# A change to a kernel

A Trainium2 kernel in raw Bass. Each change is traced through the code before it is run; then its result is given, and at the end why.

## The inputs

From the reference program:

~~~python
kernel_name = 'mk_prb_d1_jaxref_r4_9d34b8'
_drawn_inputs = setup_inputs
def setup_inputs(seed: int=0):
    np.random.seed(seed)
    _w = jnp.asarray
    def _L0_attn_setup():
        import jax, jax.numpy as jnp
        import numpy as np
        B, L, C, H, W = (4, 1024, 256, 16, 128)
        D = C // H
        STRIDE = W // 2
        def _local_attention(x, w_qkv, b_qkv, w_out, b_out):
            b, l, c = x.shape
            pad = -l % W
            x = jnp.pad(x, ((0, 0), (0, pad), (0, 0)))
            lp = l + pad
            qkv = (x @ w_qkv + b_qkv).reshape(b, lp, 3, H, D).transpose(2, 0, 3, 1, 4)
            q, k, v = (qkv[0], qkv[1], qkv[2])
            nw = (lp - W) // STRIDE + 1
            idx = jnp.arange(nw)[:, None] * STRIDE + jnp.arange(W)[None, :]
            qw = q[:, :, idx, :]
            kw = k[:, :, idx, :]
            vw = v[:, :, idx, :]
            scores = jnp.einsum('bhnqd,bhnkd->bhnqk', qw, kw) / jnp.sqrt(jnp.float32(D))
            probs = jax.nn.softmax(scores, axis=-1)
            ow = jnp.einsum('bhnqk,bhnkd->bhnqd', probs, vw)
            o = ow.transpose(0, 2, 3, 1, 4).reshape(b, nw * W, c)
            o = o @ w_out + b_out
            return o[:, :l, :]
        key = jax.random.key(seed)
        k0, k1, k2 = jax.random.split(key, 3)
        s = 0.02
        return {'x': jax.random.normal(k0, (B, L, C), jnp.float32), 'w_qkv': jax.random.normal(k1, (C, 3 * C), jnp.float32) * s, 'b_qkv': jnp.zeros((3 * C,), jnp.float32), 'w_out': jax.random.normal(k2, (C, C), jnp.float32) * s, 'b_out': jnp.zeros((C,), jnp.float32)}
    _L0_attn_in = _L0_attn_setup()
    def _L0_ffn_setup():
        import jax, jax.numpy as jnp
        import numpy as np
        TOP_K = 2
        key = jax.random.key(seed)
        k1, k2, k3, k4 = jax.random.split(key, 4)
        B, T, D, H, E = (2, 512, 256, 512, 8)
        x = jax.random.normal(k1, (B, T, D), dtype=jnp.float32)
        w12 = jax.random.normal(k2, (E, 2 * H, D), dtype=jnp.float32) * D ** (-0.5)
        w3 = jax.random.normal(k3, (E, D, H), dtype=jnp.float32) * H ** (-0.5)
        gate_w = jax.random.normal(k4, (E, D), dtype=jnp.float32) * D ** (-0.5)
        return {'x': x, 'w12': w12, 'w3': w3, 'gate_w': gate_w}
    _L0_ffn_in = _L0_ffn_setup()
    _d = {'L0_attn_x': _L0_attn_in['x'], 'L0_attn_w_qkv': _L0_attn_in['w_qkv'], 'L0_attn_b_qkv': _L0_attn_in['b_qkv'], 'L0_attn_w_out': _L0_attn_in['w_out'], 'L0_attn_b_out': _L0_attn_in['b_out'], 'L0_ffn_w12': _L0_ffn_in['w12'], 'L0_ffn_w3': _L0_ffn_in['w3'], 'L0_ffn_gate_w': _L0_ffn_in['gate_w']}
    _x0 = _d['L0_attn_x']
    _d['L0_attn_x'] = jax.random.normal(jax.random.fold_in(jax.random.key(seed), 1), (8, 512, 256), dtype=_x0.dtype)
    del _x0
    return _d
def setup_inputs(seed=0):
    import zlib
    import numpy as np
    out = dict(_drawn_inputs(seed))
    spreads = {'L0_attn_b_qkv': (0.0, 0.285), 'L0_attn_b_out': (0.0, 0.1)}
    factors = {'L0_attn_w_qkv': 7.014}
    for name, (base, spread) in spreads.items():
        noise = np.random.default_rng([zlib.crc32(name.encode()), seed]).standard_normal(out[name].shape)
        drawn = base * np.exp(spread * noise) if base else spread * noise
        out[name] = jnp.asarray(drawn.astype(out[name].dtype))
    for name, factor in factors.items():
        out[name] = (out[name] * factor).astype(out[name].dtype)
    return out
~~~

## The kernel

This version passes the check below. Parts that the changes do not touch are left out, as marked.

~~~python
# ... lines 1 to 4 stand in the diff
BF16 = mybir.dt.bfloat16
F32R = mybir.dt.float32r
I32 = mybir.dt.int32
U32 = mybir.dt.uint32
ALU = mybir.AluOpType
ACT = mybir.ActivationFunctionType
AX_X = mybir.AxisListType.X
P = 128
B, L, D = 8, 512, 256
NC_D = D // P
TB = L // P
NT = B * TB
H, HD = 16, 16
WIN, STRIDE = 128, 64
NWIN = L // WIN
SPAN = STRIDE * (NWIN - 1) + WIN
HH = H // 2
UNITS = 2 * NWIN
HQ = HH // 2
SCALE = float(HD) ** -0.5
E, FH = 8, 512
FC = FH // P
SLOT_TILES = (2 * B * L + E * (P - 1)) // P
XS_TILES = SLOT_TILES + 1
# ... lines 29 to 34 stand in the diff
EPS = 1e-5
BANK = 512
FAR = -3.0e38
ROUND = 1.5 * 2.0 ** 23
Q_LEVELS = (0, 0, 1, 0, 2, 1)
# ... lines 40 to 45 stand in the diff
class Count:
    def __init__(self, start=0, per=0):
        self.base, self.n, self.per = start, 0, per
    def add(self, k=1):
        self.n += k
        return self.base + self.n
    def now(self, less=0):
        return self.base + (self.n - less)
@contextmanager
def loop(eng, times, *counts):
    starts = [c.now() for c in counts]
    with eng.Fori(0, times) as i:
        for c, s in zip(counts, starts):
            c.base, c.n = i * c.per + s, 0
        yield i
        for c in counts:
            assert c.n == c.per, (c.n, c.per)
    for c, s in zip(counts, starts):
        c.base, c.n = s + times * c.per, 0
# ... lines 65 to 67 left out
def layer(nc, x, wqkv, bqk, bv, wout, bout, gate, wexp, out):
    with ExitStack() as ctx:
# ... lines 70 to 74 left out
        def sem(name):
            return ctx.enter_context(nc.semaphore(name))
        xn_dram = nc.dram_tensor("xn_scratch", (B * L, D), F32, kind="Internal").ap()
        ys_dram = nc.dram_tensor("ys_scratch", (DUMP_ROW + SLOT_TILES * P, D), F32, kind="Internal").ap()
        pd_dram = nc.dram_tensor("parts_scratch", (B, NPART, 2, H, HD, SPAN), BF16, kind="Internal").ap()
        xt_dram = nc.dram_tensor("xt_scratch", (B, P, NC_D, SPAN), F32, kind="Internal").ap()
        rows_dram = nc.dram_tensor("rows_scratch", (EXTRA * L, D), F32, kind="Internal").ap()
        WS = shared("WS", [P, 2, 2, 2, NC_D, FH], F32R)
        XN = sb("XN", [P, NT, D])
        WALL = sb("WALL", [P, E * WE])
        QS = sb("QS", [STK, 2, H, SPAN], BF16)
        KS = sb("KS", [STK, 2, H, SPAN], BF16)
        XTS = shared("XTS", [P, 2, 2, NC_D, P], F32R)
        WORK = sb("WORK", [P, 4928])
# ... lines 89 to 105 left out
        EJ = sb("EJ", [1, XS_TILES], I32)
        nq = 4 * SPAN // 2
        PARTS = WORK[:, 0:NPART * nq].bitcast(BF16).rearrange("p (l k t) -> p l k t", l=NPART, k=4)
        at = NPART * nq
# ... lines 110 to 115 left out
        at = 0
# ... lines 117 to 125 left out
        at = NPART * nq + 3 * SPAN + 2 * BANK
        HID = work(2 * FH).rearrange("p (b n) -> p b n", b=2)
        YS = (OSB[:].rearrange("p h d -> p (h d)"), OTS[:].rearrange("p c n -> p (c n)"))
        at = 0
        def temp(n, dt=F32):
            nonlocal at
            at += n
# ... lines 133 to 139 stand in the diff
        BEFORE = temp(P)
        ONES = temp(P)
        STAT = temp(NT * 6).rearrange("p (t s) -> p t s", s=6)
        MEAN, VAR, DIF, STD, RS, TMP = (temp(NT) for _ in range(6))
# ... lines 144 to 151 stand in the diff
        NTL, INCT, BASE = (temp(E) for _ in range(3))
        ONE8 = temp(E)
# ... lines 154 to 161 stand in the diff
        n = E + NT + XS_TILES
        LANE = CF[:, n:n + P]
        KTI = CF[:, n + P:n + P + KT]
        LANE_OWN = CF[:, n + P + KT:n + P + KT + 1]
# ... lines 166 to 176 stand in the diff
        PS = ctx.enter_context(nc.psum_tensor("PS", [P, 8 * BANK], F32))
        def bank(k, n=1):
            return PS[:, k * BANK:(k + n) * BANK]
        S_BANKS = bank(0, 2)
        ST_BANK = (bank(2), bank(3))
        O_BANK, T_BANK, W_BANK, R_BANK = bank(4), bank(5), bank(6), bank(7)
        TOK_BANK = (bank(5), bank(6))
        FIRST_BANK = (bank(2), bank(3), bank(4), bank(7))
        FIRST_STEP = NT // 4
# ... lines 186 to 192 stand in the diff
        consts_made = sem("consts_made")
        var_ready = sem("var_ready")
# ... lines 195 to 201 stand in the diff
        xt_out = sem("xt_out")
        xnt_in = sem("xnt_in")
        bv_ready, bv_full = sem("bv_ready"), sem("bv_full")
# ... lines 205 to 211 left out
        tiles_ready = sem("tiles_ready")
        places_made, tags_made = sem("places_made"), sem("tags_made")
        map_full, map_taken, map_done = sem("map_full"), sem("map_taken"), sem("map_done")
        t_full, t_free = sem("t_full"), sem("t_free")
        w_full, w_free = sem("w_full"), sem("w_free")
        s_full, s_free = sem("s_full"), sem("s_free")
        mh_ready = sem("mh_ready")
        st_full, probs_ready = sem("st_full"), sem("probs_ready")
        o_full, o_free = sem("o_full"), sem("o_free")
        r_full, r_free = sem("r_full"), sem("r_free")
# ... lines 222 to 228 stand in the diff
        xs_in = [sem("xs_in0"), sem("xs_in1")]
        xt_full, xt_high, xt_free = sem("xt_full"), sem("xt_high"), sem("xt_free")
# ... lines 231 to 238 left out
        rest_in = [sem("rest_in0"), sem("rest_in1")]
        extra_in = [sem("extra_in0"), sem("extra_in1")]
# ... lines 241 to 245 left out
        def pair_counts():
            return dict(T=Count(0, 2 * (UNITS + NWIN)), W=Count(0, 2 * 8), S=Count(0, 2 * UNITS),
                        ST=Count(0, 4 * UNITS), O=Count(0, 2 * NWIN), R=Count(0, 2 * NWIN),
                        NB=Count(0, 2), QK=Count(0, 8))
        CONSTS = 22
        PAIR_STEPS = 2 * (UNITS + NWIN + 4 + 3 * NWIN)
        def weights_of(eng, j, half):
            at = eng.value_load(EJ[0:1, bass.ds(j, 1)], min_val=0, max_val=E - 1) * WE
            return WALL[:, bass.ds(at, 2 * NC_D * FH)].rearrange("p (c h n) -> p c h n", c=NC_D, h=2)[:, :, half, :]
        def low_part(eng, j, k, half):
            weights = weights_of(eng, j, half)
            eng.wait_ge(high_ready[half], j + 1)
            eng.tensor_tensor(out=WS[:, 1 - k, half, 1], in0=weights, in1=WS[:, 1 - k, half, 0].bitcast(F32),
                              op=ALU.subtract).then_inc(low_ready[half], 1)
        @block.sync
        def _(sp):
            xv = x.rearrange("(t p) d -> p t d", p=P)
            for g in range(4):
                sp.dma_start(XN[:, 8 * g:8 * g + 8, :], xv[:, 8 * g:8 * g + 8, :]).then_inc(x_in[g], 16)
            nv = xn_dram.rearrange("(t p) d -> p t d", p=P)
            for g in range(4):
# ... lines 267 to 292 stand in the diff
                    sp.wait_ge(w_full, b * 8)
                sp.dma_start(XNT, xt_dram[bass.ds(b + 1, 1)].rearrange("o p c t -> (o p) c t")).then_inc(xnt_in, 16)
            sp.wait_ge(xt_out, 16 * (B - 1))
            load_tokens(0, True)
# ... lines 297 to 311 stand in the diff
                sp.dma_start(ov[:, t, :], XN[:, t, :]).then_inc(out_done, 16)
            for b in range(EXTRA):
                begin(b, b % 2)
                load_tokens(b + 1)
                sp.wait_ge(r_free, (b + 1) * NWIN + 1)
# ... lines 317 to 338 stand in the diff
                sp.dma_start(ov[:, k * TB:(k + 1) * TB, :], XR[:, k * TB:(k + 1) * TB, :]).then_inc(out_done, 16)
            send(LAST)
            sp.wait_ge(out_done, 16 * B)
        @block.gpsimd
        def _(pool):
# ... lines 344 to 381 left out
            def link(ins):
                ins.then_inc(pool_step, 1)
                pool.wait_ge(pool_step, step.add())
# ... lines 385 to 395 left out
            link(pool.tensor_scalar(out=TILE, in0=slots, scalar1=1.0 / P, scalar2=-(P - 1) / (2.0 * P),
                                    op0=ALU.mult, op1=ALU.add))
            link(pool.tensor_scalar(out=TILE, in0=TILE, scalar1=ROUND, scalar2=None, op0=ALU.add, op1=ALU.bypass))
            link(pool.tensor_scalar(out=TILE, in0=TILE, scalar1=-ROUND, scalar2=None, op0=ALU.add, op1=ALU.bypass))
            pool.sem_inc(tiles_ready, 1)
            link(pool.tensor_scalar(out=TMPS, in0=TILE, scalar1=-float(P), scalar2=None, op0=ALU.mult, op1=ALU.bypass))
# ... lines 402 to 412 stand in the diff
            def scatter(j):
                pool.indirect_dma_start(ys_dram, bass.IndirectOffsetOnAxis(SIDX[:, j:j + 1], 0),
                                        YS[j % 2], None).then_inc(y_out[j % 2], 16)
            pool.wait_ge(map_done, 1)
            pool.wait_ge(parts_out, (EXTRA + 1) * PARTS_OUT)
# ... lines 418 to 429 left out
            pool.sem_inc(y_stored, 1)
        @block.scalar
        def _(act):
            c = pair_counts()
            act.dma_start(GW, gate).then_inc(gate_in, 16)
# ... lines 435 to 439 left out
            act.sem_inc(probs_ready, 2)
            act.sem_inc(ht_free, 1)
# ... lines 442 to 444 left out
            def take_part(blk, bk, full, n):
                if blk == 0:
                    wait_some(act, parts_out, c["NB"].now() * PARTS_OUT)
                    c["NB"].add()
# ... lines 449 to 473 stand in the diff
            def exps(u, q):
                act.wait_ge(st_full, c["ST"].add())
                act.activation(PT[:, 2 * (u % 2) + q, :], ST_BANK[q], ACT.Exp, scale=SCALE).then_inc(probs_ready, 1)
            def take_turned():
# ... lines 478 to 489 stand in the diff
                        exps(u, 1)
                    if not (last and u == UNITS - 1):
# ... lines 492 to 498 stand in the diff
                        exps(u + 1, 0)
# ... lines 500 to 510 stand in the diff
                take_turned()
                if not last:
                    exps(0, 1)
            exps(0, 0)
            exps(0, 1)
            for stage in range(2):
                if stage == 0:
# ... lines 518 to 527 stand in the diff
                    weights = weights_of(act, j, half)
                    if used is not None:
                        act.wait_ge((h1_full, h2_full)[half], used)
# ... lines 531 to 537 stand in the diff
                act.wait_ge(probs_ready, c["ST"].now() + 2)
                def take_tanh(j, k):
                    act.wait_ge(h1_full, j + 1)
                    act.activation(HID[:, k, :], bank(2 * k), ACT.Tanh, scale=0.5).then_inc(tanh_ready, 1)
                def take_ht(j):
                    act.wait_ge(ht_full, j + 1)
                    act.activation(HTS, bank(6).rearrange("p (c n) -> p c n", c=FC), ACT.Copy).then_inc(ht_free, 1)
# ... lines 545 to 548 left out
                def take_y(j, k, stored):
                    act.wait_ge(y_full, j + 1)
                    wait_some(act, y_out[k], 16 * stored)
                    act.activation(YS[k], bank(7)[:, 0:D], ACT.Copy).then_inc(ys_ready, 1)
                take_xt(0, 0)
                take_xt(1, 1)
                act.wait_ge(rows_out, 16 * EXTRA)
# ... lines 556 to 575 left out
                act.wait_ge(high_ready[1], XS_TILES)
                act.sem_inc(phase_done, 1)
                act.wait_ge(phase_done, 3)
        @block.vector
        def _(dve):
            c = pair_counts()
            step = Count(0, 0)
            def link(ins):
                ins.then_inc(dve_step, 1)
                dve.wait_ge(dve_step, step.add())
            def tt(o, a, b, op):
                return dve.tensor_tensor(out=o, in0=a, in1=b, op=op)
            def ts(o, a, s1, s2, op0, op1):
                return dve.tensor_scalar(out=o, in0=a, scalar1=s1, scalar2=s2, op0=op0, op1=op1)
            def red(o, a, op, **kw):
                return dve.tensor_reduce(out=o, in_=a, axis=AX_X, op=op, **kw)
            def wide(v, n=E):
                return v.unsqueeze(2).to_broadcast([P, v.shape[1], n])
            for s in (o_free, r_free, w_free, ys_ready):
                dve.sem_inc(s, 1)
            dve.sem_inc(g_done, 2)
            dve.sem_inc(hid_done, 2)
            dve.sem_inc(xt_free, 2)
            def variance(g):
                lo, hi = 8 * g, 8 * g + 8
                dve.wait_ge(x_in[g], 16)
                for t in range(lo, hi):
                    dve.bn_stats(out=STAT[:, t, :], in_=XN[:, t, :]).then_inc(dve_step, 1)
                    step.add()
                dve.wait_ge(dve_step, step.now())
# ... lines 606 to 608 left out
                tt(tmp, ve, vo, ALU.add).then_inc(dve_step, 1)
                step.add()
                tt(mean, me, mo, ALU.add).then_inc(dve_step, 1)
                step.add()
                link(tt(dif, me, mo, ALU.subtract))
                ts(mean, mean, 0.5, None, ALU.mult, ALU.bypass).then_inc(dve_step, 1)
# ... lines 615 to 618 left out
                dve.sem_inc(var_ready, 1)
# ... lines 620 to 636 left out
            dve.wait_ge(consts_made, CONSTS)
            link(dve.tensor_copy(REV, CF[:, 0:E]))
# ... lines 639 to 648 stand in the diff
                if first:
                    link(rest)
                else:
                    rest.then_inc(w_free, 1)
                    dve.wait_ge(w_free, c["W"].now() + 1)
                link(dve.tensor_copy(PARTS[:, 1, blk, :], REST))
                tt(PARTS[:, 2, blk, :], REST, PARTS[:, 1, blk, :], ALU.subtract).then_inc(parts_ready, 1)
            def take_values(n):
                dve.wait_ge(w_full, c["W"].add())
                dve.tensor_copy(VW[:, n, :, 0:HD], W_BANK[:, 0:D].rearrange("p (h d) -> p h d", d=HD)
                                ).then_inc(w_free, 1)
            def route(half):
                ts_ = slice(half * HALF, (half + 1) * HALF)
                def top(scores, most, one_hot):
                    link(red(most, scores, ALU.max))
                    link(tt(EQ[:, ts_, :], scores, wide(most), ALU.is_equal))
                    link(tt(KEY[:, ts_, :], EQ[:, ts_, :], REV.unsqueeze(1).to_broadcast([P, HALF, E]), ALU.mult))
# ... lines 666 to 680 stand in the diff
            for n in range(0, NWIN, 2):
                dve.tensor_copy(VW[:, n:n + 2, :, 0:HD], TOK_BANK[n // 2].rearrange("p (n h d) -> p n h d", n=2, d=HD)
# ... lines 683 to 691 left out
            dve.sem_inc(ranks_taken, 1)
            dve.sem_inc(early_done, 1)
# ... lines 694 to 700 left out
            def take_max():
                wait_some(dve, mh_ready, c["S"].now())
                dve.wait_ge(s_full, c["S"].add())
                red(MNEG[:], S_BANKS.rearrange("p (h k) -> p h k", k=WIN), ALU.max, negate=True).then_inc(s_free, 1)
                dve.wait_ge(s_free, c["S"].now())
                link(dve.tensor_copy(MH[:, 0:HH], MNEG[:]))
                tt(MH[:, HH:2 * HH], MNEG[:], MH[:, 0:HH], ALU.subtract).then_inc(mh_ready, 1)
            def take_negm(k):
                dve.wait_ge(t_full, c["T"].add())
# ... lines 710 to 719 left out
            dve.sem_inc(bases_ready, 1)
# ... lines 721 to 724 left out
            dve.sem_inc(temps_done, 1)
            def norm():
                dve.wait_ge(o_free, c["O"].now() + 1)
# ... lines 728 to 740 left out
            def project(rest, b, n):
                if rest is not None:
# ... lines 743 to 746 left out
                    tt(row(b * TB + n), R_BANK[:, 0:D], total, ALU.add).then_inc(r_free, 1)
                else:
                    dve.wait_ge(r_full, c["R"].add())
                    tt(row(b * TB + n), R_BANK[:, 0:D], BOUT[:], ALU.add).then_inc(r_free, 1)
            def extra(t):
                dve.wait_ge(extra_in[t // TB], 64)
                total = XR[:, t, :]
                link(tt(total, total, XN[:, t, :], ALU.add))
# ... lines 755 to 767 stand in the diff
                dve.sem_inc(map_taken, 1)
                hi, lo = MAP[:, 0, :], MAP[:, 1, :]
                link(dve.scalar_tensor_tensor(out=MA, in0=hi, scalar=float(P), in1=lo, op0=ALU.mult, op1=ALU.add))
                link(ts(MB, hi, 0.0, float(P), ALU.is_gt, ALU.mult))
# ... lines 772 to 778 left out
                dve.sem_inc(map_done, 1)
            def batch(b, par, first=None, rest=None, last=False):
                for u in range(UNITS):
                    if u % 2 == 1 and u > 1:
                        c["T"].add(1)
                    if rest is not None and u == 2:
                        dve.wait_ge(y_stored, 1)
                    if not (last and u == UNITS - 1):
                        take_negm((u + 1) % 2)
                    if not last:
                        if u < 4:
                            split(u)
                        elif u < 6:
                            take_values(u - 4)
                    if u in (2, 4, 6):
                        norm()
                    if u == 6 and not last:
# ... lines 796 to 803 stand in the diff
                        dve.wait_ge(xn_out, 64)
                        if rest is not None:
                            dve.wait_ge(rest_in[par], rest)
                    if u % 2 == 1 and u > 1:
                        project(rest, b, u // 2 - 1)
                    if last:
                        extra(u)
                norm()
                if not last:
                    take_values(3)
                c["T"].add(1)
                project(rest, b, NWIN - 1)
            for stage in range(2):
# ... lines 817 to 829 left out
                dve.wait_ge(r_free, c["R"].now() + 1)
                def hidden(j, k):
                    dve.wait_ge(tanh_ready, j + 1)
                    dve.scalar_tensor_tensor(out=HID[:, k, :], in0=HID[:, k, :], scalar=1.0, in1=bank(2 * k),
                                             op0=ALU.add, op1=ALU.mult).then_inc(g_done, 1)
                    dve.wait_ge(g_done, j + 3)
                    dve.wait_ge(h2_full, j + 1)
                    tt(HID[:, k, :], HID[:, k, :], bank(2 * k + 1), ALU.mult).then_inc(hid_done, 1)
# ... lines 838 to 854 left out
                dve.wait_ge(low_ready[1], XS_TILES)
                dve.sem_inc(phase_done, 1)
                dve.wait_ge(phase_done, 3)
        @block.tensor
        def _(pe):
            c = pair_counts()
            def mm(o, a, b, start=True, stop=True):
                return pe.matmul(o, a, b, start=start, stop=stop)
# ... lines 863 to 872 left out
            def turn_pair(i):
# ... lines 874 to 876 left out
                for ch in range(NC_D):
                    for k in range(2):
                        last = pe.transpose(TOK_BANK[i % 2][:, (2 * ch + k) * P:(2 * ch + k + 1) * P],
                                            XN[:, 2 * i + k, ch * P:(ch + 1) * P], IDF[:])
                last.then_inc(tok_full, 1)
            def score_pair(i):
# ... lines 883 to 907 stand in the diff
                pe.wait_ge(w_free, c["W"].now() + 1)
                project_block(W_BANK[:, 0:SPAN], blk, XNT, w_full)
                c["W"].add()
            def values(n):
                pe.wait_ge(w_free, c["W"].now() + 1)
# ... lines 913 to 917 left out
            mm(bank(0)[:, NT * E:2 * NT * E], ONES, MASK.rearrange("p t e -> p (t e)")).then_inc(ranks_full, 1)
            def scores(par, u):
                n, half = u // 2, u % 2
                wait_some(pe, s_free, c["S"].now())
# ... lines 922 to 927 left out
            def shift_row():
                pe.wait_ge(mh_ready, c["S"].now())
                wait_some(pe, t_free, c["T"].now())
                pe.transpose(T_BANK[0:STK, 0:P // 2].bitcast(BF16), MH[:], IDB[:]).then_inc(t_full, 1)
                c["T"].add()
            def shifted(par, u):
                n, half = u // 2, u % 2
                w = slice(n * STRIDE, n * STRIDE + WIN)
                pe.wait_ge(t_free, c["T"].now())
                for q in range(2):
                    pe.wait_ge(probs_ready, c["ST"].now() + 1)
# ... lines 939 to 945 left out
            def weighted(u, behind):
                n, half = u // 2, u % 2
                if half == 0:
                    pe.wait_ge(o_free, c["O"].now() + 1)
                pe.wait_ge(probs_ready, c["ST"].now() + 2 - behind)
# ... lines 951 to 957 left out
            def turn():
                pe.wait_ge(o_free, c["O"].now() + 1)
                pe.wait_ge(t_free, c["T"].now())
# ... lines 961 to 965 left out
            def project(tfree):
                pe.wait_ge(t_free, tfree)
                pe.wait_ge(r_free, c["R"].now() + 1)
                for ch in range(NC_D):
# ... lines 970 to 976 stand in the diff
            shift_row()
            scores(0, 1)
            shifted(0, 0)
# ... lines 980 to 990 stand in the diff
                for u in range(UNITS):
                    if u % 2 == 1 and u > 1:
                        turn()
                    if not last:
# ... lines 995 to 1001 stand in the diff
                        weighted(u - 1, 2)
                    if not (last and u == UNITS - 1):
                        shift_row()
                    if 1 < u < UNITS - 1:
                        weighted(u - 1, 2)
                    if u < UNITS - 2:
                        scores(par, u + 2)
                    elif not last:
# ... lines 1010 to 1020 stand in the diff
                    if u % 2 == 1 and u > 1:
                        project(c["T"].now(0 if last and u == UNITS - 1 else 1))
                weighted(UNITS - 1, 0)
                if not last:
                    shifted(1 - par, 0)
                turn()
                project(c["T"].now())
            for stage in range(2):
# ... lines 1029 to 1040 left out
                pe.wait_ge(r_full, c["R"].now())
                pe.wait_ge(o_free, c["O"].now() + 1)
                pe.wait_ge(t_free, c["T"].now())
# ... lines 1044 to 1050 stand in the diff
                    pe.wait_ge(xt_free, j + 1)
                    for ch in range(NC_D):
                        last = pe.transpose(bank(4 + k)[:, ch * P:(ch + 1) * P], XS[:, k, ch * P:(ch + 1) * P], IDF[:])
                    last.then_inc(xt_full, 1)
                def up(j, k, half):
# ... lines 1056 to 1058 left out
                    pe.wait_ge(low_ready[half], j + 1)
# ... lines 1060 to 1086 left out
                pe.wait_ge(r_free, c["R"].now() + 1)
                with pe.Fori(0, SLOT_TILES // 2) as i:
                    for k in range(2):
                        j = 2 * i + k
                        up(j + 1, 1 - k, 0)
                        at = expert(j)
# ... lines 1093 to 1100 left out
                pe.sem_inc(phase_done, 1)
                pe.wait_ge(phase_done, 3)
# ... lines 1103 to 1131 left out
~~~

## The check

Each version is built for the chip and then run in the instruction-level simulator with its race detector on. The run must end, and the outputs must be finite and agree with the reference within bounds. A version can fail by a data race, a semaphore race, a deadlock, NaN or inf, wrong values, a read of memory that it has not written, or a refusal by the build. The simulator fills memory that was never written with NaN and refuses most reads of bytes that still belong to an earlier tile.

## Change 1, to the kernel above

~~~diff
--- before.py
+++ after.py
@@ -1,4 +1,5 @@
 from contextlib import ExitStack, contextmanager
+from functools import partial
 import concourse.bass as bass
 from concourse import mybir
 F32 = mybir.dt.float32
@@ -29,6 +30,8 @@
 KT = 2 * NT
 DUMP_ROW = 2 * B * L
 EARLY = 4
+LATE = 6
+PLACES_POOL = 48
 LAST = B - 1
 EXTRA = 2
 WE = NC_D * 2 * FH + FC * D
@@ -40,6 +43,8 @@
 K_LEVELS = (0, 1, 0, 2, 0, 1)
 NLEV = len(Q_LEVELS)
 STK = NLEV * HD
+BLOCKS = (0, 2, 1, 3)
+CHUNKS = 4
 NPART = 3
 PARTS_OUT = 4 * NPART * 16
 MID_PAIRS = (B - 4) // 2
@@ -133,7 +138,8 @@
             assert at <= E * WE
             v = WALL[:, at - n:at]
             return v if dt == F32 else v.bitcast(dt)
-        XT = temp(NC_D * NT * P).rearrange("p (c n) -> p c n", c=NC_D)
+        at = EARLY * WE
+        XT = temp(NC_D * 3 * L).rearrange("p (c n) -> p c n", c=NC_D)
         GW = temp(NC_D * E).rearrange("p (c e) -> p c e", c=NC_D)
         BV = temp(NC_D)
         BVB = temp(NC_D * P).rearrange("p (c n) -> p c n", c=NC_D)
@@ -144,8 +150,10 @@
         G, EQ, KEY, G2, MASK = (temp(NT * E).rearrange("p (t e) -> p t e", e=E) for _ in range(5))
         REV = temp(E)
         KM = temp(NT)
-        assert at <= EARLY * WE
-        at = EARLY * WE
+        NINT = 3 + NT + XS_TILES + P + KT + 1 + XS_TILES
+        INTS = temp(E + NINT, I32)
+        assert at <= LATE * WE
+        at = LATE * WE
         OH1, OH2, RANK, SLOT, PICK = (temp(NT * E).rearrange("p (t e) -> p t e", e=E) for _ in range(5))
         TOT, INC, EXC, RMASK = (temp(NT * E) for _ in range(4))
         M1, M2, E2, PA = (temp(NT) for _ in range(4))
@@ -154,8 +162,6 @@
         CMP = temp(E * NT).rearrange("p (e t) -> p e t", e=E)
         CMPJ = temp(XS_TILES * E).rearrange("p (j e) -> p j e", e=E)
         EJF = temp(XS_TILES)
-        NINT = 3 + NT + XS_TILES + P + KT + 1 + XS_TILES
-        INTS = temp(E + NINT, I32)
         CF = temp(E + NINT)
         TH = CF[:, E:E + NT]
         JI = CF[:, E + NT:E + NT + XS_TILES]
@@ -166,11 +172,17 @@
         DUMP = CF[:, n + P + KT + 1:n + P + KT + 1 + XS_TILES]
         SLOTF = temp(KT).rearrange("p (k t) -> p k t", k=2)
         TILE, IN_TILE, TMPS = (temp(KT) for _ in range(3))
-        HIT = temp(KT * XS_TILES // 2, BF16).rearrange("p (s j) -> p s j", j=XS_TILES)
-        TAG = temp(KT * XS_TILES, BF16).rearrange("p (s v j) -> p s v j", v=2, j=XS_TILES)
+        HIT = CMPJ.rearrange("p j e -> p (j e)").bitcast(BF16).rearrange("p (s j) -> p s j", j=XS_TILES)
+        flat = XN[:].rearrange("p t d -> p (t d)")
+        TAG = flat[:, 4 * D:22 * D].bitcast(BF16).rearrange("p (s v j) -> p s v j", v=2, j=XS_TILES)
+        PLACE_A = flat[:, 22 * D:32 * D].bitcast(BF16).rearrange("p (s m) -> p s m", m=P)
+        PLACE_B = temp((KT - 40) * P // 2, BF16).rearrange("p (s m) -> p s m", m=P)
         MAP = temp(2 * XS_TILES).rearrange("p (v j) -> p v j", v=2)
         MA, MB = temp(XS_TILES), temp(XS_TILES)
-        PLACE = XN[:, 8:24, :].rearrange("p t d -> p (t d)").bitcast(BF16).rearrange("p (s m) -> p s m", m=P)
+        def place(s):
+            return PLACE_A[:, s, :] if s < 40 else PLACE_B[:, s - 40, :]
+        def xt_at(t):
+            return ((0 if t < TB else 1 + (t // TB - 1) % 2) * TB + t % TB) * P
         assert 2 * NT * D + NT * D == E * WE
         YG = WALL[:, 0:2 * NT * D].rearrange("p (t k d) -> p t k d", k=2, d=D)
         XR = WALL[:, 2 * NT * D:].rearrange("p (t d) -> p t d", d=D)
@@ -186,7 +198,7 @@
         BV_BANK = bank(1)[:, NT * E:NT * E + D]
         HALF = NT // 2
         MAP_BANK = bank(7)[:, D:D + 2 * XS_TILES]
-        QUARTER = KT // 4
+        PIECE = KT // 8
         x_in = [sem(f"x_in{g}") for g in range(4)]
         gate_in = sem("gate_in")
         consts_in = sem("consts_in")
@@ -195,7 +207,6 @@
         std_ready = sem("std_ready")
         xn_ready = sem("xn_ready")
         tok_full, tok_free = sem("tok_full"), sem("tok_free")
-        gates_full = sem("gates_full")
         first_full = sem("first_full")
         values_taken = sem("values_taken")
         temps_done = sem("temps_done")
@@ -222,7 +233,8 @@
         part0_ready = sem("part0_ready")
         parts_ready = sem("parts_ready")
         parts_out = sem("parts_out")
-        stack_in = [sem("stack_in0"), sem("stack_in1")]
+        stack_in = [[sem(f"stack_in{par}_{half}") for half in range(2)] for par in range(2)]
+        scored = sem("scored")
         weights_in = sem("weights_in")
         phase_done = sem("phase_done")
         y_stored = sem("y_stored")
@@ -267,26 +279,28 @@
                 sp.wait_ge(xn_ready, 8 * g + 8)
                 sp.dma_start(nv[:, 8 * g:8 * g + 8, :], XN[:, 8 * g:8 * g + 8, :]).then_inc(xn_out, 16)
             def stacks(nb, par, at_once=False):
-                def of(l, k):
-                    return pd_dram[bass.ds(nb, 1), l, k].rearrange("o h d t -> (o h d) t")
-                def out_(k):
-                    for blk in (2 * k, 2 * k + 1):
-                        sp.wait_ge(parts_ready, nb * 4 + (blk + 1))
+                def of(l, k, half):
+                    return pd_dram[bass.ds(nb, 1), l, k, half * HH:(half + 1) * HH].rearrange("o h d t -> (o h d) t")
+                def out_(half):
+                    for i in range(2):
+                        blk = BLOCKS[2 * half + i]
+                        sp.wait_ge(parts_ready, nb * 4 + (2 * half + i + 1))
                         for l in range(NPART):
-                            sp.dma_start(of(l, k)[(blk % 2) * P:(blk % 2 + 1) * P], PARTS[:, l, blk, :]
-                                         ).then_inc(parts_out, 16)
-                def back(k, stack, levels):
-                    sp.wait_ge(parts_out, nb * PARTS_OUT + (2 if at_once else k + 1) * (PARTS_OUT // 2))
-                    for l in range(NLEV):
-                        sp.dma_start(stack[HD * l:HD * l + HD, par],
-                                     of(levels[l], k).rearrange("(h d) t -> d h t", d=HD)).then_inc(stack_in[par], 16)
+                            sp.dma_start(of(l, blk // 2, half), PARTS[:, l, blk, :]).then_inc(parts_out, 16)
+                def back(half):
+                    sp.wait_ge(parts_out, nb * PARTS_OUT + (2 if at_once else half + 1) * (PARTS_OUT // 2))
+                    for k, stack, levels in ((0, QS, Q_LEVELS), (1, KS, K_LEVELS)):
+                        for l in range(NLEV):
+                            sp.dma_start(stack[HD * l:HD * l + HD, par, half * HH:(half + 1) * HH],
+                                         of(levels[l], k, half).rearrange("(h d) t -> d h t", d=HD)
+                                         ).then_inc(stack_in[par][half], 16)
                 out_(0)
                 if at_once:
                     out_(1)
-                back(0, QS, Q_LEVELS)
+                back(0)
                 if not at_once:
                     out_(1)
-                back(1, KS, K_LEVELS)
+                back(1)
             stacks(0, 0, at_once=True)
             def load_tokens(b, first=False):
                 if not first:
@@ -297,15 +311,9 @@
             sp.wait_ge(first_full, 4 + NWIN)
             rv = rows_dram.rearrange("(t p) d -> p t d", p=P)
             ov = out.rearrange("(t p) d -> p t d", p=P)
-            yv = ys_dram[0:DUMP_ROW].rearrange("(k t p) d -> p t k d", k=2, p=P)
             def begin(b, par):
                 sp.wait_ge(r_free, b * NWIN + 1)
                 stacks(b + 1, 1 - par)
-            def rest(b, done):
-                t = bass.ds(b * TB, TB)
-                sp.dma_start(XR[:, t, :], xv[:, t, :]).then_inc(done, 16)
-                for k in range(2):
-                    sp.dma_start(YG[:, t, k, :], yv[:, t, k, :]).then_inc(done, 16)
             def send(b):
                 sp.wait_ge(r_free, b * NWIN + (NWIN + 1))
                 t = bass.ds(b * TB, TB)
@@ -317,22 +325,14 @@
                 t = slice(b * TB, (b + 1) * TB)
                 sp.dma_start(rv[:, t, :], XN[:, t, :]).then_inc(rows_out, 16)
             sp.wait_ge(rows_out, 16 * EXTRA)
-            sp.wait_ge(y_stored, 1)
-            sp.wait_ge(phase_done, 3)
-            rest(EXTRA, rest_in[0])
             with sp.Fori(0, MID_PAIRS) as i:
                 for par in range(2):
                     b = 2 * i + (EXTRA + par)
                     begin(b, par)
                     load_tokens(b + 1)
-                    rest(b + 1, rest_in[1 - par])
                     send(b)
             b = LAST - 1
             begin(b, 0)
-            rest(b + 1, rest_in[1])
-            for k in range(EXTRA):
-                sp.dma_start(XN[:, k * TB:(k + 1) * TB, :], rv[:, k * TB:(k + 1) * TB, :]).then_inc(extra_in[k], 16)
-                rest(k, extra_in[k])
             send(b)
             for k in range(EXTRA):
                 sp.wait_ge(extra_ready, (k + 1) * TB)
@@ -402,11 +402,10 @@
             link(pool.tensor_tensor(out=IN_TILE, in0=slots, in1=TMPS, op=ALU.add))
             pool.wait_ge(xn_out, 64)
             pool.wait_ge(tok_full, NT // 2)
-            for q in range(4):
-                for i in range(q * QUARTER, (q + 1) * QUARTER):
-                    last = pool.tensor_scalar(out=PLACE[:, i, :], in0=LANE, scalar1=IN_TILE[:, i:i + 1], scalar2=None,
-                                              op0=ALU.is_equal, op1=ALU.bypass)
-                last.then_inc(places_made, 1)
+            pool.sem_inc(tiles_ready, 1)
+            for i in range(PLACES_POOL):
+                pool.tensor_scalar(out=place(i), in0=LANE, scalar1=IN_TILE[:, i:i + 1], scalar2=None,
+                                   op0=ALU.is_equal, op1=ALU.bypass).then_inc(places_made, 1)
             def gather(j):
                 pool.indirect_dma_start(XS[:, j % 2, :], None, xn_dram,
                                         bass.IndirectOffsetOnAxis(GIDX[:, j:j + 1], 0)).then_inc(xs_in[j % 2], 16)
@@ -449,25 +448,37 @@
                 act.wait_ge(full, n)
                 act.activation(PARTS[:, 0, blk, :], bk[:, 0:SPAN], ACT.Identity,
                                bias=BQK[:, blk:blk + 1]).then_inc(part0_ready, 1)
+            def load_expert(e):
+                n = WE // CHUNKS
+                for c in range(CHUNKS):
+                    w = slice(e * WE + c * n, e * WE + (c + 1) * n)
+                    act.dma_start(WALL[:, w], wexp[:, w]).then_inc(weights_in, 16)
             take_sqrt(0)
             take_sqrt(1)
             for i in range(NT // 2):
+                if 2 <= i < 2 + EARLY:
+                    act.wait_ge(x_in[3], 16)
+                    load_expert(i - 2)
                 act.wait_ge(tok_full, i + 1)
-                act.activation(XT[:, :, 2 * i * P:2 * (i + 1) * P],
+                if i >= 6 and i % 2 == 0:
+                    act.wait_ge(scored, i - 2)
+                    act.wait_ge(xt_out, 16 * (i // 2 - 2))
+                at = xt_at(2 * i)
+                act.activation(XT[:, :, at:at + 2 * P],
                                TOK_BANK[i % 2].rearrange("p (c n) -> p c n", c=NC_D), ACT.Copy).then_inc(tok_free, 1)
                 if i in (3, 7):
                     take_sqrt((i + 1) // 4 + 1)
                 if i == FIRST_STEP:
                     act.wait_ge(consts_in, 80)
-                    for blk in range(4):
-                        take_part(blk, FIRST_BANK[blk], first_full, blk + 1)
+                    for n, blk in enumerate(BLOCKS):
+                        take_part(blk, FIRST_BANK[blk], first_full, n + 1)
                 if i % 2 == 0 and i:
                     src = i // 2 - 1
                     act.wait_ge(tok_free, i)
                     if src:
-                        act.dma_start(xt_dram[src], XT[:, :, src * L:src * L + SPAN]).then_inc(xt_out, 16)
+                        act.dma_start(xt_dram[src], XT[:, :, xt_at(src * TB):xt_at(src * TB) + SPAN]).then_inc(xt_out, 16)
             act.wait_ge(tok_free, NT // 2)
-            act.dma_start(xt_dram[B - 1], XT[:, :, (B - 1) * L:(B - 1) * L + SPAN]).then_inc(xt_out, 16)
+            act.dma_start(xt_dram[B - 1], XT[:, :, xt_at((B - 1) * TB):xt_at((B - 1) * TB) + SPAN]).then_inc(xt_out, 16)
             act.wait_ge(gap_ready, 2)
             act.activation(E2, PA, ACT.Exp).then_inc(e2_ready, 1)
             c["T"].add(1)
@@ -478,12 +489,20 @@
                 act.wait_ge(t_full, c["T"].add())
                 act.activation(OTS[:], T_BANK[:, 0:D].rearrange("p (c n) -> p c n", c=NC_D), ACT.Copy
                                ).then_inc(t_free, 1)
-            def load_expert(e):
-                act.dma_start(WALL[:, e * WE:(e + 1) * WE], wexp[:, e * WE:(e + 1) * WE]).then_inc(weights_in, 16)
-            def batch(first=None, after=None, last=False):
+            xv = x.rearrange("(t p) d -> p t d", p=P)
+            rv = rows_dram.rearrange("(t p) d -> p t d", p=P)
+            yv = ys_dram[0:DUMP_ROW].rearrange("(k t p) d -> p t k d", k=2, p=P)
+            def rest(b, done):
+                t = bass.ds(b * TB, TB)
+                act.dma_start(XR[:, t, :], xv[:, t, :]).then_inc(done, 16)
+                for k in range(2):
+                    act.dma_start(YG[:, t, k, :], yv[:, t, k, :]).then_inc(done, 16)
+            def rows_back(b):
+                t = slice(b * TB, (b + 1) * TB)
+                act.dma_start(XN[:, t, :], rv[:, t, :]).then_inc(extra_in[b], 16)
+                rest(b, extra_in[b])
+            def batch(first=None, last=False):
                 for u in range(UNITS):
-                    if after and u == 3:
-                        act.wait_ge(y_stored, 1)
                     if u % 2 == 1 and u > 1:
                         take_turned()
                     if u > 0:
@@ -492,7 +511,7 @@
                         c["T"].add(1)
                     if not last:
                         if u < 4:
-                            take_part(u, W_BANK, w_full, c["W"].add())
+                            take_part(BLOCKS[u], W_BANK, w_full, c["W"].add())
                         else:
                             c["W"].add(1)
                     if u < UNITS - 1:
@@ -500,11 +519,11 @@
                     if first == 0 and u == 0:
                         act.wait_ge(early_done, 1)
                         act.wait_ge(xt_out, 16 * (B - 1))
-                        for e in range(EARLY):
+                        for e in range(EARLY, LATE):
                             load_expert(e)
                     if first == 1 and u == 4:
                         act.wait_ge(map_done, 1)
-                        for e in range(EARLY, E):
+                        for e in range(LATE, E):
                             load_expert(e)
                 if not last:
                     exps(0, 0)
@@ -518,10 +537,16 @@
                     for b in range(EXTRA):
                         batch(first=b)
                 else:
-                    with loop(act, MID_PAIRS, c["T"], c["W"], c["ST"], c["NB"]):
+                    act.wait_ge(y_stored, 1)
+                    rest(EXTRA, rest_in[0])
+                    with loop(act, MID_PAIRS, c["T"], c["W"], c["ST"], c["NB"]) as i:
                         for par in range(2):
-                            batch(after=True)
+                            rest(2 * i + (EXTRA + 1 + par), rest_in[1 - par])
+                            batch()
+                    rest(LAST, rest_in[1])
+                    rows_back(0)
                     batch()
+                    rows_back(1)
                     batch(last=True)
                     break
                 def high_part(j, k, half, used=None):
@@ -531,7 +556,7 @@
                     act.activation(WS[:, 1 - k, half, 0], weights, ACT.Copy
                                    ).then_inc(high_ready[half], 1)
                 act.wait_ge(temps_done, 1)
-                act.wait_ge(weights_in, 16 * E)
+                act.wait_ge(weights_in, 16 * E * CHUNKS)
                 act.wait_ge(map_done, 1)
                 high_part(0, 0, 0)
                 high_part(0, 0, 1)
@@ -639,10 +664,11 @@
             dve.wait_ge(consts_in, 80)
             for k in range(NC_D):
                 dve.tensor_copy(BVB[:, k, :], BV[:, k:k + 1].to_broadcast([P, P])).then_inc(bv_ready, 1)
-            def split(blk, first=False):
+            def split(n, first=False):
+                blk = BLOCKS[n]
                 wait_some(dve, parts_ready, c["QK"].now())
                 dve.wait_ge(part0_ready, c["QK"].add())
-                dve.wait_ge(*((first_full, blk + 1) if first else (w_full, c["W"].add())))
+                dve.wait_ge(*((first_full, n + 1) if first else (w_full, c["W"].add())))
                 bk = FIRST_BANK[blk] if first else W_BANK
                 rest = dve.scalar_tensor_tensor(out=REST, in0=bk[:, 0:SPAN], scalar=BQK[:, blk:blk + 1],
                                                 in1=PARTS[:, 0, blk, :], op0=ALU.add, op1=ALU.subtract)
@@ -666,15 +692,15 @@
                     link(red(KM[:, ts_], KEY[:, ts_, :], ALU.max))
                     link(tt(one_hot, KEY[:, ts_, :], wide(KM[:, ts_]), ALU.is_equal))
                 g, g2, oh1, oh2 = (v[:, ts_, :] for v in (G, G2, OH1, OH2))
-                dve.wait_ge(gates_full, half + 1)
+                dve.wait_ge(scored, (half + 1) * HALF // 2)
                 link(dve.tensor_copy(g, bank(half)[:, 0:HALF * E].rearrange("p (t e) -> p t e", e=E)))
                 top(g, M1[:, ts_], oh1)
                 link(dve.scalar_tensor_tensor(out=g2, in0=oh1, scalar=FAR, in1=g, op0=ALU.mult, op1=ALU.add))
                 top(g2, M2[:, ts_], oh2)
                 tt(MASK[:, ts_, :], oh1, oh2, ALU.add).then_inc(mask_ready, 1)
                 tt(PA[:, ts_], M2[:, ts_], M1[:, ts_], ALU.subtract).then_inc(gap_ready, 1)
-            for blk in range(4):
-                split(blk, True)
+            for n in range(4):
+                split(n, True)
             route(0)
             route(1)
             dve.wait_ge(first_full, 4 + NWIN)
@@ -755,13 +781,17 @@
                 weigh(t)
                 dve.sem_inc(extra_ready, 1)
             def tags(q):
-                s = slice(q * QUARTER, (q + 1) * QUARTER)
-                if q == 0:
-                    dve.wait_ge(tiles_ready, 1)
-                link(tt(HIT[:, s, :], JI.unsqueeze(1).to_broadcast([P, QUARTER, XS_TILES]), wide(TILE[:, s], XS_TILES),
+                s = slice(q * PIECE, (q + 1) * PIECE)
+                hit = HIT[:, (q % 2) * PIECE:(q % 2 + 1) * PIECE, :]
+                link(tt(hit, JI.unsqueeze(1).to_broadcast([P, PIECE, XS_TILES]), wide(TILE[:, s], XS_TILES),
                         ALU.is_equal))
-                tt(TAG[:, s, 0, :], HIT[:, s, :], wide(KTI[:, s], XS_TILES), ALU.mult).then_inc(tags_made, 1)
-                ts(TAG[:, s, 1, :], HIT[:, s, :], LANE_OWN, None, ALU.mult, ALU.bypass).then_inc(tags_made, 1)
+                tt(TAG[:, s, 0, :], hit, wide(KTI[:, s], XS_TILES), ALU.mult).then_inc(tags_made, 1)
+                ts(TAG[:, s, 1, :], hit, LANE_OWN, None, ALU.mult, ALU.bypass).then_inc(tags_made, 1)
+                if q:
+                    dve.wait_ge(tags_made, 2 * q)
+            def places():
+                tt(PLACE_B[:, PLACES_POOL - 40:, :], LANE.unsqueeze(1).to_broadcast([P, KT - PLACES_POOL, P]),
+                   wide(IN_TILE[:, PLACES_POOL:], P), ALU.is_equal).then_inc(places_made, KT - PLACES_POOL)
             def take_map():
                 dve.wait_ge(map_full, 1)
                 link(dve.tensor_copy(MAP.rearrange("p v j -> p (v j)"), MAP_BANK))
@@ -796,8 +826,13 @@
                         take_values(2)
                     if not (last and u >= UNITS - 2):
                         take_max()
-                    if first == 0 and u >= UNITS - 4:
-                        tags(u - (UNITS - 4))
+                    if first == 0 and u >= 3:
+                        if u == 3:
+                            dve.wait_ge(tiles_ready, 2)
+                        tags(u - 3)
+                    if first == 1 and u < 2:
+                        tags(5 + u)
+                        (places if u == 0 else partial(tags, 7))()
                     if first == 1 and u == 2:
                         take_map()
                     if u == 3:
@@ -883,25 +918,23 @@
                 pe.wait_ge(tok_free, i + 1)
                 for t in (2 * i, 2 * i + 1):
                     for ch in range(NC_D):
-                        last = mm(bank(t // HALF)[:, (t % HALF) * E:(t % HALF + 1) * E], XT[:, ch, t * P:(t + 1) * P], GW[:, ch, :],
+                        last = mm(bank(t // HALF)[:, (t % HALF) * E:(t % HALF + 1) * E], XT[:, ch, xt_at(t):xt_at(t) + P], GW[:, ch, :],
                                   ch == 0, ch == NC_D - 1)
-                return last
+                last.then_inc(scored, 1)
             turn_pair(0)
             pe.wait_ge(gate_in, 16)
             for i in range(1, NT // 2):
                 turn_pair(i)
-                last = score_pair(i - 1)
-                if i == HALF // 2:
-                    last.then_inc(gates_full, 1)
+                score_pair(i - 1)
                 if i == FIRST_STEP:
                     pe.wait_ge(consts_in, 80)
-                    for blk in range(4):
+                    for blk in BLOCKS:
                         project_block(FIRST_BANK[blk][:, 0:SPAN], blk, XT, first_full)
             pe.wait_ge(bv_ready, NC_D)
             for ch in range(NC_D):
                 last = mm(BV_BANK, BVB[:, ch, :], WOUT[:, ch, :], ch == 0, ch == NC_D - 1)
             last.then_inc(bv_full, 1)
-            score_pair(NT // 2 - 1).then_inc(gates_full, 1)
+            score_pair(NT // 2 - 1)
             for n in range(NWIN):
                 project_values(TOK_BANK[n // 2][:, (n % 2) * D:(n % 2 + 1) * D], n, XT, first_full)
             def queries_keys(blk):
@@ -970,7 +1003,8 @@
                     last = mm(R_BANK[:, 0:D], OTS[:, ch, :], WOUT[:, ch, :], ch == 0, ch == NC_D - 1)
                 last.then_inc(r_full, 1)
                 c["R"].add()
-            pe.wait_ge(stack_in[0], 2 * NLEV * 16)
+            for half in range(2):
+                pe.wait_ge(stack_in[0][half], 2 * NLEV * 16)
             pe.wait_ge(ranks_taken, 1)
             pe.wait_ge(values_taken, NWIN // 2)
             scores(0, 0)
@@ -980,11 +1014,11 @@
             loads = Count(2 * NLEV * 16, 2 * NLEV * 16)
             def slot_map():
                 pe.wait_ge(r_free, c["R"].now() + 1)
-                for q in range(4):
-                    pe.wait_ge(places_made, q + 1)
+                pe.wait_ge(places_made, KT)
+                for q in range(8):
                     pe.wait_ge(tags_made, 2 * q + 2)
-                    for s in range(q * QUARTER, (q + 1) * QUARTER):
-                        last = mm(MAP_BANK, PLACE[:, s, :], TAG[:, s, :, :].rearrange("p v j -> p (v j)"),
+                    for s in range(q * PIECE, (q + 1) * PIECE):
+                        last = mm(MAP_BANK, place(s), TAG[:, s, :, :].rearrange("p v j -> p (v j)"),
                                   s == 0, s == KT - 1)
                 last.then_inc(map_full, 1)
             def batch(b, par, first=None, last=False):
@@ -995,7 +1029,7 @@
                         if u == 0:
                             pe.wait_ge(xnt_in, b * 16 + 16)
                         if u < 4:
-                            queries_keys(u)
+                            queries_keys(BLOCKS[u])
                         else:
                             values(u - 4)
                     if u in (1, UNITS - 1):
@@ -1010,11 +1044,11 @@
                         if u == UNITS - 2:
                             if par == 1:
                                 loads.add(2 * NLEV * 16)
-                            pe.wait_ge(stack_in[1 - par], loads.now())
+                            pe.wait_ge(stack_in[1 - par][u - (UNITS - 2)], loads.now())
                         scores(1 - par, u + 2 - UNITS)
                     if u < UNITS - 1:
                         shifted(par, u + 1)
-                    if first == 1 and u == 1:
+                    if first == 1 and u == 2:
                         slot_map()
                     if first == 1 and u == 3:
                         pe.wait_ge(map_taken, 1)
@@ -1044,7 +1078,7 @@
                 pe.wait_ge(w_free, c["W"].now() + 1)
                 pe.wait_ge(s_free, c["S"].now())
                 pe.wait_ge(probs_ready, c["ST"].now() + 2)
-                pe.wait_ge(weights_in, 16 * E)
+                pe.wait_ge(weights_in, 16 * E * CHUNKS)
                 pe.wait_ge(temps_done, 1)
                 def tokens(j, k):
                     pe.wait_ge(xs_in[k], (j - k) * 8 + 16)
~~~

### Trace

1. The diff, hunk by hunk:
   - Constants: `LATE = 6`, `PLACES_POOL = 48`, `BLOCKS = (0, 2, 1, 3)`, `CHUNKS = 4`; `partial` is imported.
   - `WALL` temps start at `EARLY * WE`. `XT` shrinks to three batch slots, `INTS` moves to the lower group, and the upper group starts at `LATE * WE`.
   - `HIT` aliases `CMPJ`. `TAG` and `PLACE_A` lie in `XN`, `PLACE_B` in `WALL`.
   - `gates_full` becomes `scored`, and `stack_in` becomes a 2x2 list by par and half.
   - sync: stacks move by head half; `rest` and the row reloads leave the queue.
   - gpsimd: 48 places and a second `tiles_ready`.
   - scalar: early expert loads in chunks, `XT` slot reuse, `rest` and `rows_back`.
   - vector: `split(n)`, eight `tags` pieces, `places()`.
   - tensor: `scored`, block order, split initial waits, `slot_map` at u 2, and a new index in the stack wait inside `batch`.

2. Space. WE = 2*2*512 + 4*256 = 3072, so each temp group has 6144 words. SLOT_TILES = 9208//128 = 71, XS_TILES = 72, NINT = 372. Lower group: 3072+16+2+256+256+192+192+1280+8+32+380 = 5686, which fits. Upper group: 1280+1024+128+24+8+256+576+72+380+64+192+1536+144+144 = 5828, which fits.
   `TAG` needs 64*2*72 = 9216 bf16, and 18*256 words give 9216. `PLACE_A` has 2560 words, 5120 bf16, which is 40 places. `HIT` has 1152 bf16, 16 rows of 72, two pieces of 8. All views close.

3. Slot reuse in `XT`. Batch 0 keeps slot 0; odd batches take slot 1, later even ones slot 2. At i = 6 tile 12 overwrites batch 1. The waits are `scored` >= 4, pairs 0 to 3 (batch 1 being pairs 2 and 3), and `xt_out` >= 16, with only src 1 issued so far. At i = 14 they are 12 and 80: pairs through 11, sources 1 to 5. Source i//2-1 is issued after the wait, so no other DMA can fill the count. PE reaches `score_pair(3)` at its i = 4 without needing the i = 6 copy, so there is no cycle. The last source, batch 7, reads slot 1, matching its writer.

4. Routing. `scored` >= 8 covers pairs 0 to 7, tiles 0 to 15, bank 0; 16 covers the rest. This matches the old increment after `score_pair(7)`. It closes.

5. Early expert loads write `WALL[0:4*WE]`, where no temp now lives; the local `c` in `load_expert` does not touch the outer counts. Experts 4 and 5 cover the lower temps and wait for `early_done` and `xt_out`. Whether every `INTS` read lies before `early_done` depends on left-out lines; the printed `consts_made` wait precedes the `REV` copy from `CF`. Experts 6 and 7 wait for `map_done`, which follows the map matmuls. `weights_in` totals 16*8*4 = 512 and both waits on it, on scalar and on tensor, are for that.

6. Tags and places. Batch 0 runs `tags(0..4)` at u 3 to 7. Batch 1 runs 5, places at u 0, then 6 and 7 at u 1. Is a `HIT` half overwritten while read? `tags(q)` ends by waiting `tags_made` >= 2q, so piece q-1 is done before q+1 takes its half. `tiles_ready` >= 2 follows gpsimd's `xn_out` and `tok_full` waits, which frees `XN`, and follows the linked `IN_TILE`.
   `places_made` reaches 48 + 16 = 64 only when both writers finish. The 16 rides on one vector instruction. The Trainium skill's overview states 1 for compute semaphores, and nothing printed shows a build check on it, so a small doubt remains.

7. Does batch 1's output overwrite `TAG` at tile 4? Vector's first `project` in that batch waits `r_full`, whose matmul follows `slot_map` on PE. The Trainium skill's TensorE page says matmuls complete in program order, so this is ordered. `slot_map` at u 2 comes after `weighted(1, 2)` and `scores(par, 4)`, which vector needs before its `take_map` at u 2. No cycle appears.

8. Scalar's `rest`: it follows `phase_done` >= 3 on that engine and `y_stored`. The loop issues 3, 4, 5, 6 on `rest_in` 1, 0, 1, 0, then 7 on 1. `rows_back` follows the `rows_out` wait. These close.

9. Stack writers. For batch nb, `out_(0)` sends blocks 0 and 2, 6 DMAs, `parts_out` +96. `back(0)` waits for that and issues 12 DMAs on `stack_in[par][0]`, +192. Then `out_(1)` waits for blocks 1 and 3, and `back(1)` issues 12 DMAs into `stack[HD * l:HD * l + HD, par, half * HH:(half + 1) * HH]` with half 1, on `stack_in[par][1]`. The block order agrees with `parts_ready` and with `take_part` and `split`.

10. Stack readers. At the start both halves of par 0 are waited for. In `batch` the code is:
   `if u == UNITS - 2:` / `if par == 1:` / `loads.add(2 * NLEV * 16)` / `pe.wait_ge(stack_in[1 - par][u - (UNITS - 2)], loads.now())` / `scores(1 - par, u + 2 - UNITS)`.
   Which level holds the wait? It stands at the column of `if par == 1:`, under `if u == UNITS - 2:`, while `scores` stands one level out. So at u = 6 PE waits for `stack_in[1][0]` >= 192 in batch 0 and issues `scores(1, 0)`. At u = 7 the condition is false, no stack wait is issued, and `scores(1, 1)` follows. The index can only ever be 0.

11. Is half 1 ordered some other way at u = 7? `scores` has `n, half = u // 2, u % 2`, so `scores(1, 1)` is half 1, heads 8 to 15; its operand lines are left out, but the half is taken from u. The writes are the 12 DMAs on `stack_in[1][1]`. The only wait on any half-1 semaphore is the initial one on `stack_in[0][1]`. The half-0 count says nothing of them: `back(1)` is issued after `back(0)`, behind the `parts_out` round trip.
   The DMA page of the Trainium skill gives the completion semaphore as the only order available. PE's other waits (among them `s_free`, `t_free`, `w_free`, `probs_ready`) come from engines that do not wait for `back(1)`. The old single semaphore at 192 covered all 12 DMAs, both halves; the new 192 covers only half 0.
   In batch 0 slot 1 of the stacks is filled for the first time, so a late transfer would also give unwritten data. The missing order holds on every schedule and recurs in each later batch.

12. Ranking. The unordered read of `QS` and `KS`, par 1, half 1, by PE at u = 7 of batch 0 against sync's `back(1)` DMAs is certain and is met first. The increment of 16 in `places()` is only a doubt about the build. The forecast is a data race reported by the detector, whether or not the DMA happens to land in time.

Verdict before the run: it fails with a data race (chance of passing: 5 in 100).

### Result

The version failed with a data race.

~~~text
RaceCondition: Single-core race (core 0)
READ(KS) without proper synchronization with prior op WRITE(KS) that updates stack_in1_1 to 112, but this READ only waited on stack_in1_1 >= 0. The prior op is SDMA packets on HWDGE queue of SP (qSPDynamicHW) engines 0,1,2,3,4,5,6,7,8,9,10,11,12,13,14,15 (#75 on engine 0).
Prior Instruction I-146 :  SP DMACopy out=[dt.bfloat16@KS_set+7680:[[10240, 16], [320, 8], [1, 320]]] in=[dt.bfloat16@parts_scratch_set+614400:[[320, 16], [5120, 8], [1, 320]]] queue=qSPDynamicHW mode=Copy oob_is_err=True cce_op=AluOpType.bypass single_packet=False ant_dge_precooked=True  update:S[stack_in1_1]+=16
Current Instruction I-4789 :  PE Matmult wait:S[s_free]>=9 out=[dt.float32@PS_set:[[4096, 128], [1, 128]]] in=[dt.bfloat16@KS_set+7680:[[10240, 96], [1, 128]], dt.bfloat16@QS_set+7680:[[10240, 96], [1, 128]]] start_tensor_calc=True stop_tensor_calc=True tile_size=(128, 128) tile_position=(0, 0) 
~~~

## Why change 1 failed

Another version passed the same check. Against the failing version:

~~~diff
--- before.py
+++ after.py
@@ -1041,10 +1041,9 @@
                     if u < UNITS - 2:
                         scores(par, u + 2)
                     elif not last:
-                        if u == UNITS - 2:
-                            if par == 1:
-                                loads.add(2 * NLEV * 16)
-                            pe.wait_ge(stack_in[1 - par][u - (UNITS - 2)], loads.now())
+                        if u == UNITS - 2 and par == 1:
+                            loads.add(2 * NLEV * 16)
+                        pe.wait_ge(stack_in[1 - par][u - (UNITS - 2)], loads.now())
                         scores(1 - par, u + 2 - UNITS)
                     if u < UNITS - 1:
                         shifted(par, u + 1)
~~~

In `batch` on PE, `pe.wait_ge(stack_in[1 - par][u - (UNITS - 2)], loads.now())` stands under `if u == UNITS - 2:`, so its second index is always 0. `scores(1 - par, u + 2 - UNITS)` runs at both u = 6 and u = 7.

In batch 0, u = 6 waits for `stack_in[1][0]` >= 192. At u = 7, `scores(1, 1)` starts with no stack wait. I-4789 carries only `s_free` >= 9: two scores before the loop plus seven at u 0 to 6.

Sync's `back(1)` writes that half. Six QS DMAs take `stack_in1_1` to 96, and the first KS DMA, I-146, takes it to 112. Its offset 7680 is 5120 for par 1 plus 8*320 for head 8, where the matmul also reads. PE had waited for 0.

The repair leaves only `loads.add` under the condition and moves the wait out one level. Half 1 is then awaited at u = 7, at 192 = 12*16. This is a cure.

The deciding rule comes from the DMA page of the Trainium skill: only the full completion count shows that the data has landed, and half 0's count says nothing of half 1's DMAs. A chip has no such order either and could read stale or unfilled heads 8 to 15 (not run).

The trace in hindsight. The forecast was right, with the right cause. Steps 10 and 11 decided it: the wait's level, then the absence of any other wait on half 1. The message names that semaphore, KS and the PE matmul.

Step 11 is too wide in "recurs in each later batch", as said of the read at u = 7. The branch is `elif not last`, so the unordered read at u = 7 occurs in batches 0 to 6. Step 9's order, stated for every nb, is false for nb = 0: `stacks(0, 0, at_once=True)` runs `out_(1)` before `back(0)`, and `back(0)` then waits for 192 on `parts_out`. The race is in the stacks of nb = 1, where the order is as step 9 gives it.

Step 6's doubt about the increment of `KT - PLACES_POOL` = 16 on one vector instruction is settled for the build and simulator: the passing version has it unchanged. The overview of the Trainium skill gives 1 for compute semaphores, and a simulator pass does not settle that for a chip. Step 5 left the `INTS` reads open because lines were left out; the passing version keeps that layout.

To carry over. When one DMA completion semaphore is split into several, list every consumer of each part and check, trip by trip and by indentation, that a wait for that part's full count precedes its first read. An index that depends on the loop variable inside a condition fixing that variable covers only one part.
